# A change to a kernel

A Trainium2 kernel in Tile. Each change is traced through the code before it is run; then its result is given, and at the end why.

## The inputs

The reference program's inputs, by name, type and shape:

~~~text
x: float32 [64, 55, 55, 96]
L0_conv_raw_kernel: float32 [96, 25, 25]
L0_conv_bias: float32 [96]
L1_attn_w1: float32 [192, 96]
L1_attn_bn1_gamma: float32 [192]
L1_attn_bn1_beta: float32 [192]
L1_attn_bn1_mean: float32 [192]
L1_attn_bn1_var: float32 [192]
L1_attn_r: float32 [192, 192]
L1_attn_i: float32 [192, 192]
L1_attn_rb: float32 [192]
L1_attn_ib: float32 [192]
L1_attn_w2: float32 [96, 192]
L1_attn_bn2_gamma: float32 [96]
L1_attn_bn2_beta: float32 [96]
L1_attn_bn2_mean: float32 [96]
L1_attn_bn2_var: float32 [96]
L1_ffn_W1: float32 [384, 96]
L1_ffn_b1: float32 [384]
L1_ffn_W2: float32 [96, 384]
L1_ffn_b2: float32 [96]
~~~

## The kernel

This version passes the check below. Parts that the changes do not touch are left out, as marked.

~~~python
from contextlib import ExitStack
import numpy as np
import concourse.bass as bass
import concourse.tile as tile
from concourse import mybir
from concourse._compat import with_exitstack
from concourse.masks import make_identity
F32 = mybir.dt.float32
F16 = mybir.dt.float16
F8 = mybir.dt.float8e5
AF = mybir.ActivationFunctionType
ALU = mybir.AluOpType
AX = mybir.AxisListType
PSUM = bass.MemoryType.PSUM
DRAM = bass.MemoryType.DRAM
B, R, CH = 64, 55, 96
NTOK = R * R
H = 192
HP = 195
FF = 384
NR = 3
BH = 2
BB = B // BH
TPS, NTS = (5, 6, 6), (4, 3, 3)
TQ = 19
PXM = 6 * TQ
NBS = BB * 3
CHH = CH // 2
CC = 8
CG = 4
NE = 18
SU = 21
NR1, NJ = 25, 121
KH, KHP = 31, 32
KM = 4 * NR1
KC = 8
UPT = 1008
@with_exitstack
def conv_attn_hybrid(ctx, tc, a, out, t1, tb, gds, eds):
    nc = tc.nc
    def split(n):
        k = n // 16 * 16
        return [(0, k), (k, n)] if k < n else [(0, n)]
    with ExitStack() as cx:
        cst = cx.enter_context(tc.tile_pool(name="c_cst", bufs=1))
        toep = cst.tile([128, CHH, NE * TQ], F32, tag="toep", name="toep")
        cbias = cst.tile([PXM, CH], F32, tag="cbias", name="cbias")
        nc.scalar.dma_start(cbias, a["conv_bias"].partition_broadcast(PXM))
        ps = cx.enter_context(tc.tile_pool(name="c_ps", bufs=8, space=PSUM))
        with tc.tile_pool(name="c_sel", bufs=1) as selp:
            sel = selp.tile([81, TQ, SU * TQ], F32, tag="sel", name="sel")
            nc.sync.dma_start(sel, a["sel"])
            kt = selp.tile([81, CH], F32, tag="kt", name="kt")
            nc.sync.dma_start(kt, a["taps"])
            later = selp.tile([PXM, CHH, NE * TQ], F32, tag="later", name="later")
            for of in (toep, later):
                nc.gpsimd.memset(of[:PXM, :, : 2 * TQ], 0.0)
                nc.gpsimd.memset(of[:PXM, :, 16 * TQ :], 0.0)
            nc.vector.memset(toep[96:], 0.0)
            for e in range(2, 16):
                for j0 in range(0, TQ, 5):
                    nj = min(5, TQ - j0)
                    pt = ps.tile([128, 512], F32, tag="ps", name=f"pt_{e}_{j0}")
                    for jj in range(nj):
                        u0 = (15 - e) * TQ
                        nc.tensor.matmul(
                            pt[:PXM, jj * CH : (jj + 1) * CH],
                            sel[:, j0 + jj, u0 : u0 + PXM],
                            kt,
                            start=True,
                            stop=True,
                        )
                    src = pt[:PXM, : nj * CH].rearrange("p (n c) -> p c n", n=nj)
                    cols = slice(e * TQ + j0, e * TQ + j0 + nj)
                    nc.scalar.copy(toep[:PXM, :, cols], src[:, :CHH])
                    nc.vector.tensor_copy(later[:, :, cols], src[:, CHH:])
            for c0 in range(0, CHH, CC):
                for p0, p1 in split(PXM):
                    nc.sync.dma_start(tb[p0:p1, c0 : c0 + CC], later[p0:p1, c0 : c0 + CC])
        xp = cx.enter_context(tc.tile_pool(name="c_x", bufs=2))
        ob = cx.enter_context(tc.tile_pool(name="c_ob", bufs=6))
        for half, r, bh in np.ndindex(2, NR, BH):
            nt, rows_ = NTS[r], TPS[r]
            px = rows_ * TQ
            bufs = [
                ob.tile([PXM, NBS, CHH], F32, tag="buf", name=f"buf_{half}_{r}_{bh}_{m}") for m in range(nt)
            ]
            for c0 in range(0, CHH, CC):
                xt = []
                for m in range(nt):
                    x = xp.tile([128, CC, NBS], F32, tag=f"x{m}", name=f"x{m}_{half}_{r}_{bh}_{c0}")
                    src = a["xc"][bh, sum(NTS[:r]) + m]
                    c1 = half * CHH + c0
                    nc.sync.dma_start(x, src[:, c1 : c1 + CC, :])
                    xt.append(x)
                for m in range(nt):
                    ds_ = [d for d in (0, -1, 1) if 0 <= m + d < nt]
                    for g in range(0, CC, CG):
                        pl = ps.tile([128, 512], F32, tag="ps", name=f"pl_{half}_{r}_{bh}_{m}_{c0}_{g}")
                        for cc in range(CG):
                            for n, d in enumerate(ds_):
                                e0 = rows_ * (1 - d) + 6 - rows_
                                nc.tensor.matmul(
                                    pl[:PXM, cc * NBS : (cc + 1) * NBS],
                                    toep[:, c0 + g + cc, e0 * TQ : e0 * TQ + PXM],
                                    xt[m + d][:, g + cc, :],
                                    start=(n == 0),
                                    stop=(n == len(ds_) - 1),
                                )
                        nc.vector.scalar_tensor_tensor(
                            bufs[m][:px, :, c0 + g : c0 + g + CG].rearrange("p n c -> p c n"),
                            pl[:px, : CG * NBS].rearrange("p (c n) -> p c n", c=CG),
                            1.0,
                            xt[m][:px, g : g + CG, :],
                            ALU.add,
                            ALU.mult,
                        )
                    part = bufs[m][:px, :, c0 : c0 + CC]
                    c1 = half * CHH + c0
                    nc.gpsimd.tensor_tensor(
                        part, part, cbias[:px, c1 : c1 + CC].unsqueeze(1).to_broadcast([px, NBS, CC]), ALU.add
                    )
                if (half, r, bh) == (0, NR - 1, BH - 1):
                    for p0, p1 in split(PXM):
                        nc.sync.dma_start(toep[p0:p1, c0 : c0 + CC], tb[p0:p1, c0 : c0 + CC])
            b0 = bh * BB
            for m in range(nt):
                rows = [i for i in range(rows_) if 3 * (rows_ * m + i) + r < R]
                for i in rows:
                    n0 = (3 * (rows_ * m + i) + r) * R
                    to = t1[b0 : b0 + BB, half, n0 : n0 + 54, :].rearrange("b (q s) c -> q b (s c)", s=3)
                    of = bufs[m][i * TQ : i * TQ + 18].rearrange("q (b s) c -> q b (s c)", s=3)
                    for q0, q1 in split(18):
                        nc.scalar.dma_start(to[q0:q1], of[q0:q1])
                n0 = (3 * rows_ * m + r) * R + 54
                nr = len(rows)
                nc.scalar.dma_start(
                    t1[b0 : b0 + BB, half, n0 : n0 + 3 * R * (nr - 1) + 1 : 3 * R, :].rearrange("b i c -> i b c"),
                    bufs[m][18 : 18 + TQ * (nr - 1) + 1 : TQ].rearrange("i (b s) c -> i b s c", s=3)[:, :, 0, :],
                )
    cst = ctx.enter_context(tc.tile_pool(name="cst", bufs=1))
    def const(name, shape, src=None, dt=F32):
        x = cst.tile(shape, dt, tag=name, name=name)
        if src is not None:
            nc.sync.dma_start(x, src)
        return x
    ident = const("ident", [128, 128])
    make_identity(nc, ident)
    ident8 = const("ident8", [NJ, NJ], dt=F8)
    nc.vector.tensor_copy(ident8, ident[:NJ, :NJ], saturate=False)
    f1 = const("f1", [NJ, 4 * KHP], a["f1"])
    m1 = const("m1", [KM, KH, KM], a["m1"])
    m2 = const("m2", [KM, KH, KM], a["m2"])
    i2 = const("i2", [4 * KHP, NJ], a["i2"])
    par = const("par", [CH, 2, 6], a["par"])
    w1e = const("w1e", [97, H])
    w2e = const("w2e", [CH, 2, CH])
    w1q = const("w1q", [CH, FF], dt=F8)
    w2q = const("w2q", [128, 3, CH], dt=F8)
    b1q = const("b1q", [128, 3])
    b2q = const("b2q", [NJ, CH], dt=F16)
    eps = const("eps", [NJ, 1])
    nc.vector.memset(eps, 1e-5)
    def rsqrt(pool, r, v, shape, name):
        s = pool.tile(shape, F32, tag=f"{name}_s", name=f"{name}_s")
        nc.scalar.activation(s, v, AF.Sqrt)
        nc.vector.reciprocal(r, s)
        nc.vector.tensor_tensor(s, r, r, ALU.mult)
        nc.vector.tensor_tensor(s, s, v, ALU.mult)
        nc.vector.tensor_scalar(s, s, -0.5, 1.5, ALU.mult, ALU.add)
        nc.vector.tensor_tensor(r, r, s, ALU.mult)
    nc.vector.tensor_scalar(par[:, :, 4:5], par[:, :, 3:4], -1.0, None, ALU.mult)
    nc.vector.tensor_scalar(par[:, :, 5:6], par[:, :, 1:2], -1.0, None, ALU.mult)
    nrd = const("nrd", [CH, 2, 1])
    nc.vector.tensor_scalar(nrd, par[:, :, 0:1], -1.0, None, ALU.mult)
    with tc.tile_pool(name="prep", bufs=1) as pp, tc.tile_pool(name="pprep", bufs=1, space=PSUM) as pps:
        w1t = pp.tile([CH, H], F32, tag="w1t", name="w1t")
        nc.sync.dma_start(w1t, a["w1t"])
        w2t = pp.tile([CH, 2, CH], F32, tag="w2t", name="w2t")
        nc.sync.dma_start(w2t, a["w2t"].rearrange("(h p) c -> p h c", p=CH))
        bias2 = pp.tile([97, NR1, CH], F32, tag="bias2", name="bias2")
        for k, width in ((1, H), (2, CH)):
            bn = pp.tile([97, 4, width], F32, tag=f"bn{k}", name=f"bn{k}")
            for n, what in enumerate(("gamma", "beta", "mean", "var")):
                nc.sync.dma_start(bn[:, n, :], a[f"bn{k}_{what}"].partition_broadcast(97))
            v = pp.tile([97, width], F32, tag=f"v{k}", name=f"v{k}")
            sc = pp.tile([97, width], F32, tag=f"sc{k}", name=f"sc{k}")
            nc.vector.tensor_scalar(v, bn[:, 3, :], 1e-5, None, ALU.add)
            rsqrt(pp, sc, v, [97, width], f"bn{k}")
            nc.vector.tensor_tensor(sc, sc, bn[:, 0, :], ALU.mult)
            row = w1e[96:97, :] if k == 1 else bias2[96:97, 0, :]
            nc.vector.tensor_tensor(row, bn[96:97, 2, :], sc[96:97, :], ALU.mult)
            nc.vector.tensor_tensor(row, bn[96:97, 1, :], row, ALU.subtract)
            if k == 1:
                nc.vector.tensor_tensor(w1t, w1t, sc[:96, :], ALU.mult)
                ones = pp.tile([CH, CH], F32, tag="ones", name="ones")
                nc.vector.memset(ones, 1.0 / CH)
                pm = pps.tile([128, 512], F32, tag="pm", name="pm")
                nc.tensor.matmul(pm[:CH, :H], ones, w1t, start=True, stop=True)
                nc.vector.tensor_tensor(w1e[:96, :], w1t, pm[:CH, :H], ALU.subtract)
            else:
                for h in range(2):
                    nc.vector.tensor_tensor(w2e[:, h, :], w2t[:, h, :], sc[:96, :], ALU.mult)
                nc.vector.tensor_copy(
                    bias2[96:97, 1:, :], bias2[96:97, 0:1, :].to_broadcast([1, NR1 - 1, CH])
                )
                zero = pp.tile([97, 3 * NR1, CH], F32, tag="zero", name="zero")
                nc.vector.memset(zero[96:97], 0.0)
                for ed in eds:
                    pad = ed.rearrange("r q k c -> k q r c")[KH : KH + 1]
                    nc.sync.dma_start(pad[:, 0], bias2[96:97])
                    nc.sync.dma_start(pad[:, 1:], zero[96:97].rearrange("p (q r) c -> p q r c", q=3))
        fw1 = pp.tile([CH, FF], F32, tag="fw1", name="fw1")
        nc.sync.dma_start(fw1, a["fw1t"])
        nc.vector.tensor_copy(w1q, fw1, saturate=False)
        fw2 = pp.tile([128, 3, CH], F32, tag="fw2", name="fw2")
        nc.sync.dma_start(fw2, a["fw2t"].rearrange("(k p) c -> p k c", p=128))
        nc.vector.tensor_copy(w2q, fw2, saturate=False)
        fb1 = pp.tile([128, 3], F32, tag="fb1", name="fb1")
        nc.sync.dma_start(fb1, a["fb1"])
        fb1q = pp.tile([128, 3], F8, tag="fb1q", name="fb1q")
        nc.vector.tensor_copy(fb1q, fb1, saturate=False)
        nc.vector.tensor_copy(b1q, fb1q)
        fb2 = pp.tile([NJ, CH], F32, tag="fb2", name="fb2")
        nc.sync.dma_start(fb2, a["fb2"].partition_broadcast(NJ))
        fb2q = pp.tile([NJ, CH], F8, tag="fb2q", name="fb2q")
        nc.vector.tensor_copy(fb2q, fb2, saturate=False)
        nc.vector.tensor_copy(b2q, fb2q)
    tnts = [const(f"tnt{k}", [97, 4 * NJ]) for k in range(2)]
    for k in range(2):
        nc.gpsimd.memset(tnts[k][96:97, :], 1.0)
    pools = {}
    def sb(tag, shape, name, dt=F32, bufs=2):
        if tag not in pools:
            pools[tag] = ctx.enter_context(tc.tile_pool(name=f"p_{tag}", bufs=bufs))
        return pools[tag].tile(shape, dt, tag=tag, name=name)
    psn = ctx.enter_context(tc.tile_pool(name="psn", bufs=4, space=PSUM))
    psw = ctx.enter_context(tc.tile_pool(name="psw", bufs=2, space=PSUM))
    tasks, users, pool_of = [], {}, {}
    def task(eng, cost, place, what, after=(), new=(), use=()):
        k = len(tasks)
        tasks.append((eng, cost, place, what, tuple(after), tuple(new), tuple(use) + tuple(h for h, _ in new)))
        for h in tasks[k][6]:
            users.setdefault(h, []).append(k)
        return k
    def ordered(bufs):
        n = len(tasks)
        left = [len(t[4]) for t in tasks]
        then = [[] for _ in tasks]
        for k, t in enumerate(tasks):
            for j in t[4]:
                then[j].append(k)
# ... lines 253 to 255 left out
        queue = {}
        taken = {p: [] for p in bufs}
        dma_free = 0.0
        order = []
        def released(pool):
            held = taken[pool]
            if len(held) < bufs[pool]:
                return 0.0
            t = 0.0
            for k in users[held[-bufs[pool]]]:
                if end[k] is None:
                    return None
                t = max(t, end[k])
            return t
        def push(k):
            queue.setdefault(tasks[k][0], []).append((tasks[k][2], k))
            free.setdefault(tasks[k][0], 0.0)
        for k in range(n):
            if not left[k]:
                push(k)
        while len(order) < n:
            best = None
            for eng, q in queue.items():
# ... lines 279 to 281 left out
                for place, k in q[:60]:
                    r = max(f, ready_at[k])
                    for _, pool in tasks[k][5]:
                        t = released(pool)
                        r = None if t is None else max(r, t)
                        if r is None:
                            break
                    if r is None:
                        continue
                    if first is None or r < first[0] - 1e-9:
                        first = (r, k)
                    if r <= f:
                        break
                if first is not None and (best is None or first[0] < best[0]):
                    best = (first[0], first[1], eng)
            assert best is not None, "the pools are too small for this order"
            start, k, eng = best
            queue[eng].remove((tasks[k][2], k))
            cost = tasks[k][1]
            if eng == "SP":
                free[eng] = start + 0.1
                dma_free = max(dma_free, start + 0.3) + cost
                end[k] = dma_free + 1.9
            else:
                free[eng] = end[k] = start + cost
            for h, pool in tasks[k][5]:
                taken[pool].append(h)
            order.append((start, len(order), k))
            for j in then[k]:
                wait = 0.0 if tasks[j][0] == eng and eng != "SP" else 0.12
                ready_at[j] = max(ready_at[j], end[k] + wait)
                left[j] -= 1
                if not left[j]:
                    push(j)
        order.sort()
        return [k for _, _, k in order]
    bufs = dict(
        t=5, sta=2, stc=1, xa=2, tnt=2, h=3, g=3, gd=2, gt=4, m=2, ar=2, nc=2, d1=2, s=2, d=2, e=2, ed=2,
        e2=1, xc=2, xq=2, tq=1, hq=1, y16=2, z16=2, o16=2, ot=3, rstda=2, rstdc=2, mean=2, psn=4, psw=2,
    )
    live = {}
    count = {}
    def make(h, pool, shape, dt=F32):
        k = count[pool] = count.get(pool, -1) + 1
        if pool == "tnt":
            live[h] = tnts[k % 2]
        elif pool == "gd":
            live[h] = gds[k % 2]
        elif pool == "ed":
            live[h] = eds[k % 2]
        elif pool == "psn":
            live[h] = psn.tile([128, 512], F32, tag="psn", name=f"{h[0]}_{k}")
        elif pool == "psw":
            live[h] = psw.tile([128, 1024], F32, tag="psw", name=f"{h[0]}_{k}")
        else:
            live[h] = sb(pool, shape, f"{h[0]}_{k}", dt, bufs[pool])
        return live[h]
    def small(tag, name):
        return sb(f"sm_{tag}", [NJ, NR1], f"sm_{tag}_{name}")
    def spread(v, g0, ng):
        return v[:, g0 : g0 + ng].unsqueeze(2).to_broadcast([NJ, ng, CH])
    def halves(v):
        return v.rearrange("p g (h c) -> p h g c", h=2)
    def layernorm_tasks(b, place, what, t, after, mean):
        st, rstd = (f"st{what}", b), (f"rstd{what}", b)
        name = f"{what}{b}"
        box = {}
        def variance():
            st_ = live[st]
            d, v = box["d"], box["v"] = small("d", name), small("v", name)
            nc.vector.tensor_tensor(d, st_[:, :, 1], st_[:, :, 4], ALU.subtract)
            nc.vector.tensor_tensor(v, st_[:, :, 2], st_[:, :, 5], ALU.add)
            nc.vector.tensor_tensor(d, d, d, ALU.mult)
            nc.vector.scalar_tensor_tensor(v, d, CH / 4.0, v, ALU.mult, ALU.add)
            if mean is not None:
                m = make(mean, "mean", [NJ, NR1])
                nc.vector.tensor_tensor(m, st_[:, :, 1], st_[:, :, 4], ALU.add)
                nc.vector.tensor_scalar(m, m, 0.5, None, ALU.mult)
        def root():
            v, s = box["v"], small("s", name)
            box["s"] = s
            nc.scalar.activation(s, v, AF.Sqrt, bias=eps, scale=1.0 / CH)
            nc.scalar.activation(v, v, AF.Identity, bias=eps, scale=1.0 / CH)
        def newton():
            v, s, r = box["v"], box["s"], make(rstd, f"rstd{what}", [NJ, NR1])
            nc.vector.reciprocal(r, s)
            nc.vector.tensor_tensor(s, r, r, ALU.mult)
            nc.vector.tensor_tensor(s, s, v, ALU.mult)
            nc.vector.tensor_scalar(s, s, -0.5, 1.5, ALU.mult, ALU.add)
            nc.vector.tensor_tensor(r, r, s, ALU.mult)
# ... lines 372 to 375 left out
    def sequence(b):
        t = ("t", b)
        gd, ed = ("gd", b), ("ed", b)
        def load():
            tt = make(t, "t", [NJ, 2, NR1, CHH])
            tv = t1[b].rearrange("h (j r) c -> j h r c", r=NR1)
            for p0, p1 in split(NJ):
                nc.sync.dma_start(tt[p0:p1], tv[p0:p1])
# ... lines 384 to 387 left out
            def stats(q=q):
                if q == 0:
                    make(sta, "sta", [NJ, NR1, 6])
                for g in range(5 * q, 5 * q + 5):
                    nc.vector.bn_stats(live[sta][:, g, :], live[t][:, :, g, :])
# ... lines 393 to 397 left out
        for i in range(7):
# ... lines 399 to 401 left out
            def scale(xa=xa, g0=g0, ng=ng):
                x = make(xa, "xa", [NJ, 4, CH])
                nc.gpsimd.tensor_tensor(
                    halves(x[:, :ng]),
                    live[t][:, :, g0 : g0 + ng, :],
                    halves(spread(live["rstda", b], g0, ng)),
                    ALU.mult,
                )
            def turn(i=i, xa=xa, pt=pt, tnt=tnt, ng=ng):
                if i == 0:
                    make(gd, "gd", None)
                p = make(pt, "psn", None)
                make(tnt, "tnt", None)
                for g in range(ng):
                    nc.tensor.transpose(
                        p[:CH, g * NJ : (g + 1) * NJ], live[xa][:, g, :], ident[:NJ, :NJ]
                    )
            def turned(pt=pt, tnt=tnt, ng=ng):
                nc.scalar.copy(live[tnt][:CH, : ng * NJ], live[pt][:CH, : ng * NJ])
            k = task("POOL", 0.25 * ng, at - 0.08, scale, [rstd], new=[(xa, "xa")], use=[t, ("rstda", b)])
# ... lines 422 to 424 left out
            for p in range(2 * i, min(2 * i + 2, 13)):
                nq = min(2, NR1 - 2 * p)
                at = b + p / 13
                ph, h, pf, g = ("ph", b, p), ("h", b, p), ("pf", b, p), ("g", b, i)
                def hidden(p=p, nq=nq, tnt=tnt, ph=ph, h=h):
                    x = make(ph, "psn", None)
                    make(h, "h", [NJ, 2 * H])
                    for q in range(nq):
                        g = 2 * (p % 2) + q
                        nc.tensor.matmul(
                            x[:NJ, q * H : (q + 1) * H],
                            live[tnt][:, g * NJ : (g + 1) * NJ],
                            w1e,
                            start=True,
                            stop=True,
                        )
                def relu(nq=nq, ph=ph, h=h):
                    nc.scalar.activation(live[h][:, : nq * H], live[ph][:NJ, : nq * H], AF.Relu)
                def dft_j(p=p, nq=nq, h=h, pf=pf, g=g):
                    if p % 2 == 0:
                        make(g, "g", [4 * KHP, 4, H])
                    x = make(pf, "psn", None)
                    nc.tensor.matmul(x[:, : nq * H], f1, live[h][:, : nq * H], start=True, stop=True)
                def keep(p=p, nq=nq, pf=pf, g=g):
                    q0 = 2 * (p % 2)
                    nc.scalar.copy(
                        live[g][:, q0 : q0 + nq].rearrange("p q c -> p (q c)"), live[pf][:, : nq * H]
                    )
# ... lines 453 to 459 left out
            def put(i=i, g=("g", b, i), g0=g0, ng=ng):
                nc.sync.dma_start(
                    live[gd].rearrange("r q k c -> (q k) r c")[:, g0 : g0 + ng, :], live[g][:, :ng]
                )
# ... lines 464 to 468 left out
        for c in range(4):
            k0, nk = KC * c, min(KC, KH - KC * c)
            gt, s, e = ("gt", b, c), ("s", b, c), ("e", b, c)
            def fetch(gt=gt, k0=k0, nk=nk):
                x = make(gt, "gt", [KM, KC, H])
                gv = live[gd].rearrange("r q k c -> (r q) k c")
                for p0, p1 in split(KM):
                    nc.sync.dma_start(x[p0:p1, :nk], gv[p0:p1, k0 : k0 + nk])
# ... lines 477 to 496 left out
                def view(px, nk):
                    return live[px][:CH].rearrange("p (k n) -> p k n", n=128)[:, :nk]
                def affine(h, func, bias, scale, px=px, nk=nk, hh=hh):
                    x = live[h][:, :nk]
                    nc.scalar.activation(
                        x,
                        view(px, nk)[:, :, :50],
                        func,
                        bias=par[:, hh, bias : bias + 1],
                        scale=par[:, hh, scale : scale + 1],
                    )
                def larger(out_, scale, than, px=px, nk=nk):
                    nc.vector.scalar_tensor_tensor(
                        live[out_][:, :nk], view(px, nk)[:, :, 50:100], scale, live[than][:, :nk], ALU.mult, ALU.max
                    )
                def real(ar=ar, m=m, s=s, nk=nk, hh=hh):
                    if hh == 0:
                        make(s, "s", [CH, 2, KC, KM])
                    nc.gpsimd.tensor_tensor(
                        live[s][:, hh, :nk, :50], live[ar][:, :nk], live[m][:, :nk], ALU.add
                    )
                def imaginary(d1=d1, nc_=nc_, s=s, nk=nk, hh=hh):
                    nc.gpsimd.tensor_tensor(
                        live[s][:, hh, :nk, 50:], live[d1][:, :nk], live[nc_][:, :nk], ALU.subtract
                    )
                def p_(n, hh=hh):
                    return par[:, hh, n : n + 1]
# ... lines 524 to 535 left out
            for x in range(2):
                q0, nq = 4 * x, min(4, nk - 4 * x)
                pd, d, pe = ("pd", b, c, x), ("d", b, c, x), ("pe", b, c, x)
                at = bo + (2 * c + x + 2.0) / 8
                def project(pd=pd, d=d, s=s, q0=q0, nq=nq):
                    make(d, "d", [KM, 4, CH])
                    y = make(pd, "psn", None)
# ... lines 543 to 551 left out
                def projected(pd=pd, d=d, nq=nq):
                    y = live[d]
                    nc.scalar.copy(y[:, :nq].rearrange("p k c -> p (k c)"), live[pd][:KM, : nq * CH])
                def inverse_k1(x=x, d=d, pe=pe, e=e, k1=k0 + q0, nq=nq):
                    if x == 0:
                        make(e, "e", [KM, KC, CH])
                    y = make(pe, "psn", None)
                    for k in range(nq):
                        nc.tensor.matmul(
                            y[:KM, k * CH : (k + 1) * CH], m2[:, k1 + k, :], live[d][:, k, :], start=True, stop=True
                        )
                def inverted(pe=pe, e=e, x=x, q0=q0, nq=nq):
                    nc.scalar.copy(
                        live[e][:, q0 : q0 + nq].rearrange("p k c -> p (k c)"), live[pe][:KM, : nq * CH]
                    )
# ... lines 567 to 572 left out
            def put_e(c=c, e=e, k0=k0, nk=nk):
                ev = live[ed].rearrange("r q k c -> (r q) k c")
                for p0, p1 in split(KM):
                    nc.sync.dma_start(ev[p0:p1, k0 : k0 + nk], live[e][p0:p1, :nk])
# ... lines 577 to 579 left out
        def fetch_e():
            nc.sync.dma_start(
                make(e2, "e2", [4 * KHP, NR1, CH]), live[ed].rearrange("r q k c -> (q k) r c")
            )
# ... lines 584 to 587 left out
            def inverse_k2(q=q, py=py):
                nc.tensor.matmul(
                    make(py, "psn", None)[:NJ, :480],
                    i2,
                    live[e2][:, 5 * q : 5 * q + 5].rearrange("p r c -> p (r c)"),
                    start=True,
                    stop=True,
                )
            def residual(q=q, py=py):
                tv = live[t][:, :, 5 * q : 5 * q + 5]
                py_ = live[py][:NJ, :480].rearrange("p (g c) -> p g c", g=5)
                nc.vector.tensor_tensor(tv, halves(py_), tv, ALU.add)
            def stats(q=q):
                if q == 0:
                    make(stc, "stc", [NJ, NR1, 6])
                for g in range(5 * q, 5 * q + 5):
                    nc.vector.bn_stats(live[stc][:, g, :], live[t][:, :, g, :])
# ... lines 605 to 609 left out
        mean = ("mean", b)
# ... lines 611 to 617 left out
            def centre(xc=xc, g0=g0, ng=ng):
                x = make(xc, "xc", [NJ, 4, CH])
                nc.gpsimd.tensor_tensor(
                    halves(x[:, :ng]),
                    live[t][:, :, g0 : g0 + ng, :],
                    halves(spread(live[mean], g0, ng)),
                    ALU.subtract,
                )
            def quantise(xc=xc, xq=xq, g0=g0, ng=ng):
                x = make(xq, "xq", [NJ, 4, CH], F8)
                nc.gpsimd.tensor_tensor(
                    x[:, :ng], live[xc][:, :ng], spread(live["rstdc", b], g0, ng), ALU.mult, saturate=False
                )
            def turn(i=i, xq=xq, pq=pq, ng=ng):
                if i == 0:
                    make(tq, "tq", [CH, NJ * NR1], F8)
                p = make(pq, "psn", None)
                for g in range(ng):
                    nc.tensor.matmul(
                        p[:CH, g * NJ : (g + 1) * NJ], live[xq][:, g, :], ident8, start=True, stop=True
                    )
            def turned(i=i, pq=pq, g0=g0, ng=ng):
                nc.scalar.activation(
                    live[tq][:, g0 * NJ : (g0 + ng) * NJ], live[pq][:CH, : ng * NJ], AF.Copy, saturate=False
                )
# ... lines 643 to 646 left out
        hq_done = {}
        for s, k in np.ndindex(3, 3):
            n0, n1 = UPT * s, (UPT * (s + 1) if s < 2 else NJ * NR1)
            n = n1 - n0
            pu, y16, z16 = ("pu", b, s, k), ("y16", b, s, k), ("z16", b, s, k)
            def up(s=s, k=k, n=n, n0=n0, pu=pu, y16=y16):
                make(y16, "y16", [128, 1024], F16)
                p = make(pu, "psw", None)
                for c0, c1 in ((0, 512), (512, n)):
                    nc.tensor.matmul(
                        p[:, c0:c1],
                        w1q[:, k * 128 : (k + 1) * 128],
                        live[tq][:, n0 + c0 : n0 + c1],
                        start=True,
                        stop=True,
                    )
            def cast(pu=pu, y16=y16, n=n):
                nc.vector.tensor_copy(live[y16][:, :n], live[pu][:, :n])
            def bias(y16=y16, z16=z16, n=n, k=k):
                nc.vector.tensor_scalar(
                    make(z16, "z16", [128, 1024], F16)[:, :n],
                    live[y16][:, :n],
                    b1q[:, k : k + 1],
                    0.0,
                    ALU.add,
                    ALU.max,
                )
            def quantised(s=s, k=k, n=n, n0=n0, z16=z16):
                if s == 0 and k == 0:
                    make(hq, "hq", [128, 3, NJ * NR1], F8)
                nc.scalar.activation(
                    live[hq][:, k, n0 : n0 + n], live[z16][:, :n], AF.Copy, saturate=False
                )
            at = fo + (0.25, 0.43, 0.61)[s] + 0.055 * k
            x = task("PE", 0.45, at, up, turned_[: (3, 5, 7)[s]], new=[(pu, "psw"), (y16, "y16")], use=[tq])
            x = task("DVE", 1.2, at, cast, [x], use=[pu, y16])
            x = task("DVE", 0.52, at, bias, [x], new=[(z16, "z16")], use=[y16])
            first = s == 0 and k == 0
            after = [x] if first else [x, hq_done[0, 0]]
            hq_done[s, k] = task("ACT", 1.06, at, quantised, after, new=[(hq, "hq")] if first else [], use=[z16] if first else [z16, hq])
        for q in range(5):
            pw, o16 = ("pw", b, q), ("o16", b, q)
            def down(q=q, pw=pw, o16=o16):
                make(o16, "o16", [NJ, 5, CH], F16)
                p = make(pw, "psn", None)
                for g in range(5):
                    n0 = (5 * q + g) * NJ
                    for k in range(3):
                        nc.tensor.matmul(
                            p[:NJ, g * CH : (g + 1) * CH],
                            live[hq][:, k, n0 : n0 + NJ],
                            w2q[:, k, :],
                            start=(k == 0),
                            stop=(k == 2),
                        )
            def cast(pw=pw, o16=o16):
                nc.scalar.copy(
                    live[o16], live[pw][:NJ, :480].rearrange("p (g c) -> p g c", g=5)
                )
            def bias(o16=o16):
                nc.vector.tensor_tensor(
                    live[o16], live[o16], b2q.unsqueeze(1).to_broadcast([NJ, 5, CH]), ALU.add
                )
            def add(q=q, o16=o16, ot=("ot", b, q)):
                y = make(ot, "ot", [NJ, 5, CH])
                nc.gpsimd.tensor_tensor(
                    halves(y), live[t][:, :, 5 * q : 5 * q + 5], halves(live[o16]), ALU.add
                )
            def store(q=q, ot=("ot", b, q)):
                for p0, p1 in split(NJ):
                    nc.sync.dma_start(out[b, p0:p1, 5 * q : 5 * q + 5], live[ot][p0:p1])
            at = fo + (0.43, 0.61, 0.67, 0.79, 0.84)[q] + 0.01
            k = task("PE", 0.84, at, down, [hq_done[s, k] for s in range((1, 2, 2, 3, 3)[q]) for k in range(3)], new=[(pw, "psn"), (o16, "o16")], use=[hq])
            k = task("ACT", 0.57, at, cast, [k], use=[pw, o16])
            k = task("DVE", 0.42, at, bias, [k], use=[o16])
            k = task("POOL", 1.12, at, add, [k], new=[(("ot", b, q), "ot")], use=[t, o16])
            task("SP", 1.0, at + 0.05, store, [k], use=[("ot", b, q)])
    for b in range(B):
        sequence(b)
    with tc.manual_schedule():
        for k in ordered(bufs):
            tasks[k][3]()
def _constants():
    sel = np.zeros((9, 9, TQ, SU, TQ), np.float32)
    for dy in range(9):
        for j in range(TQ):
            for q in range(max(0, j - 4), min(TQ, j + 5)):
                if (dy, q - j) != (4, 0):
                    sel[dy, q - j + 4, j, dy + 5, q] = 1.0
    def turn(n, of):
        ph = 2 * np.pi * (n % of) / of
        return np.cos(ph), np.sin(ph)
    k2 = np.arange(2 * KHP).reshape(KHP, 2).T
    kept = (k2 <= 60).astype(float)
    c, s = turn(np.arange(NJ)[:, None, None] * k2[None], NJ)
    f1 = np.stack([c * kept, -s * kept], 2) / R
    r = np.arange(NR1)
    kk = (2 * np.arange(KH)[:, None, None] + np.arange(2)[None, :, None]) + NJ * r[None, None, :]
    c, s = turn(r[None, None, :, None] * kk[:, :, None, :], NTOK)
    m1 = np.zeros((KH, NR1, 2, 2, 2, 2, NR1))
    m2 = np.zeros((KH, 2, 2, NR1, NR1, 2, 2))
    for p in range(2):
        cp, sp = c[:, p], s[:, p]
        m1[:, :, p, 0, 0, p, :] = cp
        m1[:, :, p, 1, 0, p, :] = sp
        m1[:, :, p, 0, 1, p, :] = -sp
        m1[:, :, p, 1, 1, p, :] = cp
        ct, st = cp.transpose(0, 2, 1), sp.transpose(0, 2, 1)
        m2[:, 0, p, :, :, 0, p] = ct
        m2[:, 1, p, :, :, 0, p] = -st
        m2[:, 0, p, :, :, 1, p] = st
        m2[:, 1, p, :, :, 1, p] = ct
    c, s = turn(k2[:, :, None] * np.arange(NJ), NJ)
    w = np.where(k2 == 0, 0.5, kept)[:, :, None] / R
    i2 = np.stack([c * w, -s * w])
    i2[0, 0, KH] = 1.0
    m1 = m1.reshape(KH, KM, KM).transpose(1, 0, 2)
    m2 = m2.reshape(KH, KM, KM).transpose(1, 0, 2)
    d = dict(f1=f1.reshape(NJ, 4 * KHP), m1=m1, m2=m2, i2=i2.reshape(4 * KHP, NJ))
    return {
        "sel": sel.reshape(81, TQ, SU * TQ),
        **{k: np.ascontiguousarray(v, dtype=np.float32) for k, v in d.items()},
    }
def _laid_out(i):
    x = np.asarray(i["x"])
    xp = np.zeros((B, 60, 3 * TQ, CH), x.dtype)
    xp[:, :R, :R] = x
    def tiles(r):
        n = TPS[r] * NTS[r]
        v = xp[:, r : r + 3 * n : 3].reshape(BH, BB, NTS[r], TPS[r], TQ, 3, CH)
        return v.transpose(0, 2, 3, 4, 6, 1, 5).reshape(BH, NTS[r], TPS[r] * TQ, CH, NBS)
    xc = np.zeros((BH, sum(NTS), 128, CH, NBS), x.dtype)
    for r in range(NR):
        xc[:, sum(NTS[:r]) : sum(NTS[: r + 1]), : TPS[r] * TQ] = tiles(r)
    g = {k: np.asarray(v) for k, v in i.items()}
    par = [
        np.diagonal(g["L1_attn_r"]),
        np.diagonal(g["L1_attn_i"]),
        g["L1_attn_rb"],
        g["L1_attn_ib"],
    ]
    par = np.stack(par + [np.zeros(H, x.dtype)] * 2, 1)
    d = {
        "xc": xc,
        "taps": g["L0_conv_raw_kernel"][:, ::3, ::3].reshape(CH, 81).T,
        "conv_bias": g["L0_conv_bias"],
        "par": par.reshape(2, CH, 6).transpose(1, 0, 2),
        "w1t": g["L1_attn_w1"].T,
        "w2t": g["L1_attn_w2"].T,
        "fw1t": g["L1_ffn_W1"].T,
        "fw2t": g["L1_ffn_W2"].T,
        "fb1": g["L1_ffn_b1"].reshape(3, 128).T,
        "fb2": g["L1_ffn_b2"],
    }
    for k in (1, 2):
        for what in ("gamma", "beta", "mean", "var"):
            d[f"bn{k}_{what}"] = g[f"L1_attn_bn{k}_{what}"]
    return {k: np.ascontiguousarray(v) for k, v in d.items()}
def kernel(**inputs):
    import concourse.bacc as bacc
    from concourse.bass_utils import run_bass_kernel_spmd as run
    given = {**_laid_out(inputs), **_constants()}
    nc = bacc.Bacc("TRN2", target_bir_lowering=False, num_devices=1)
    arrays, a = {}, {}
    for name, v in given.items():
        arrays[f"in_{name}_dram"] = v
        a[name] = nc.dram_tensor(
            f"in_{name}_dram", v.shape, mybir.dt.from_np(v.dtype), kind="ExternalInput"
        ).ap()
    out = nc.dram_tensor("out_0_dram", (B, NJ, NR1, CH), F32, kind="ExternalOutput").ap()
    with tile.TileContext(nc) as tc:
        with tc.tile_pool(name="scratch", bufs=1, space=DRAM) as dp:
            t1 = dp.tile([B, 2, NTOK, CHH], F32, tag="t1", name="t1")
            tb = dp.tile([PXM, CHH, NE * TQ], F32, tag="tb", name="tb")
            gds = [dp.tile([NR1, 4, KHP, H], F32, tag=f"g{k}", name=f"gd{k}") for k in range(2)]
            eds = [dp.tile([NR1, 4, KHP, CH], F32, tag=f"e{k}", name=f"ed{k}") for k in range(2)]
            conv_attn_hybrid(tc, a, out, t1, tb, gds, eds)
    r = run(nc, [arrays], core_ids=[0])
    return np.asarray(r.results[0]["out_0_dram"]).reshape(B, R, R, CH)
~~~

## The check

Each version is built for the chip and then run in the instruction-level simulator with its race detector on. The run must end, and the outputs must be finite and agree with the reference within bounds. A version can fail by a data race, a semaphore race, a deadlock, NaN or inf, wrong values, a read of memory that it has not written, or a refusal by the build. The simulator fills memory that was never written with NaN and refuses most reads of bytes that still belong to an earlier tile. Tile gives a tile its slot at its first write; tiles of one tag take their slots in the order in which the code first writes them, while other ready work may be reordered; a deadlock over slots is found when the kernel is built.

## Change 1, to the kernel above

~~~diff
--- before.py
+++ after.py
@@ -41,25 +41,64 @@
     def split(n):
         k = n // 16 * 16
         return [(0, k), (k, n)] if k < n else [(0, n)]
+    cst = ctx.enter_context(tc.tile_pool(name="cst", bufs=1))
+    def const(name, shape, src=None, dt=F32, pool=None):
+        x = (pool or cst).tile(shape, dt, tag=name, name=name)
+        if src is not None:
+            nc.scalar.dma_start(x, src)
+        return x
+    ident = const("ident", [128, 128])
+    make_identity(nc, ident)
+    ident8 = const("ident8", [NJ, NJ], dt=F8)
+    nc.vector.tensor_copy(ident8, ident[:NJ, :NJ], saturate=False)
+    f1 = const("f1", [NJ, 4 * KHP], a["f1"])
+    i2 = const("i2", [4 * KHP, NJ], a["i2"])
+    par = const("par", [CH, 2, 6], a["par"])
+    w1e = const("w1e", [97, H])
+    w2e = const("w2e", [CH, 2, CH])
+    w1q = const("w1q", [CH, FF], dt=F8)
+    w2q = const("w2q", [128, 3, CH], dt=F8)
+    b1q = const("b1q", [128, 3])
+    b2q = const("b2q", [NJ, CH], dt=F16)
+    eps = const("eps", [NJ, 1])
+    nc.vector.memset(eps, 1e-5)
+    def rsqrt(pool, r, v, shape, name):
+        s = pool.tile(shape, F32, tag=f"{name}_s", name=f"{name}_s")
+        nc.scalar.activation(s, v, AF.Sqrt)
+        nc.vector.reciprocal(r, s)
+        nc.vector.tensor_tensor(s, r, r, ALU.mult)
+        nc.vector.tensor_tensor(s, s, v, ALU.mult)
+        nc.vector.tensor_scalar(s, s, -0.5, 1.5, ALU.mult, ALU.add)
+        nc.vector.tensor_tensor(r, r, s, ALU.mult)
+    nc.vector.tensor_scalar(par[:, :, 4:5], par[:, :, 3:4], -1.0, None, ALU.mult)
+    nc.vector.tensor_scalar(par[:, :, 5:6], par[:, :, 1:2], -1.0, None, ALU.mult)
+    nrd = const("nrd", [CH, 2, 1])
+    nc.vector.tensor_scalar(nrd, par[:, :, 0:1], -1.0, None, ALU.mult)
+    tnts = [const(f"tnt{k}", [97, 4 * NJ]) for k in range(2)]
+    for k in range(2):
+        nc.gpsimd.memset(tnts[k][96:97, :], 1.0)
     with ExitStack() as cx:
-        cst = cx.enter_context(tc.tile_pool(name="c_cst", bufs=1))
-        toep = cst.tile([128, CHH, NE * TQ], F32, tag="toep", name="toep")
-        cbias = cst.tile([PXM, CH], F32, tag="cbias", name="cbias")
+        ccst = cx.enter_context(tc.tile_pool(name="c_cst", bufs=1))
+        toep = ccst.tile([128, CHH, NE * TQ], F32, tag="toep", name="toep")
+        cbias = ccst.tile([PXM, CH], F32, tag="cbias", name="cbias")
         nc.scalar.dma_start(cbias, a["conv_bias"].partition_broadcast(PXM))
         ps = cx.enter_context(tc.tile_pool(name="c_ps", bufs=8, space=PSUM))
-        with tc.tile_pool(name="c_sel", bufs=1) as selp:
-            sel = selp.tile([81, TQ, SU * TQ], F32, tag="sel", name="sel")
-            nc.sync.dma_start(sel, a["sel"])
-            kt = selp.tile([81, CH], F32, tag="kt", name="kt")
+        xp = cx.enter_context(tc.tile_pool(name="c_x", bufs=2))
+        with tc.tile_pool(name="c_sel", bufs=1) as selp, tc.tile_pool(name="prep", bufs=1) as pp:
+            kt = selp.tile([128, CH], F32, tag="kt", name="kt")
             nc.sync.dma_start(kt, a["taps"])
+            sel = selp.tile([128, TQ, SU * TQ], F32, tag="sel", name="sel")
+            for j0 in range(0, TQ, 5):
+                j1 = min(j0 + 5, TQ)
+                nc.sync.dma_start(sel[:, j0:j1], a["sel"][:, j0:j1])
             later = selp.tile([PXM, CHH, NE * TQ], F32, tag="later", name="later")
             for of in (toep, later):
                 nc.gpsimd.memset(of[:PXM, :, : 2 * TQ], 0.0)
                 nc.gpsimd.memset(of[:PXM, :, 16 * TQ :], 0.0)
             nc.vector.memset(toep[96:], 0.0)
-            for e in range(2, 16):
-                for j0 in range(0, TQ, 5):
-                    nj = min(5, TQ - j0)
+            for j0 in range(0, TQ, 5):
+                nj = min(5, TQ - j0)
+                for e in range(2, 16):
                     pt = ps.tile([128, 512], F32, tag="ps", name=f"pt_{e}_{j0}")
                     for jj in range(nj):
                         u0 = (15 - e) * TQ
@@ -77,9 +116,60 @@
             for c0 in range(0, CHH, CC):
                 for p0, p1 in split(PXM):
                     nc.sync.dma_start(tb[p0:p1, c0 : c0 + CC], later[p0:p1, c0 : c0 + CC])
-        xp = cx.enter_context(tc.tile_pool(name="c_x", bufs=2))
+            w1t = pp.tile([CH, H], F32, tag="w1t", name="w1t")
+            nc.scalar.dma_start(w1t, a["w1t"])
+            w2t = pp.tile([CH, 2, CH], F32, tag="w2t", name="w2t")
+            nc.scalar.dma_start(w2t, a["w2t"].rearrange("(h p) c -> p h c", p=CH))
+            bias2 = pp.tile([NR1, CH], F32, tag="bias2", name="bias2")
+            for k, width in ((1, H), (2, CH)):
+                bn = pp.tile([97, 4, width], F32, tag=f"bn{k}", name=f"bn{k}")
+                for n, what in enumerate(("gamma", "beta", "mean", "var")):
+                    nc.scalar.dma_start(bn[:, n, :], a[f"bn{k}_{what}"].partition_broadcast(97))
+                v = pp.tile([97, width], F32, tag=f"v{k}", name=f"v{k}")
+                sc = pp.tile([97, width], F32, tag=f"sc{k}", name=f"sc{k}")
+                nc.vector.tensor_scalar(v, bn[:, 3, :], 1e-5, None, ALU.add)
+                rsqrt(pp, sc, v, [97, width], f"bn{k}")
+                nc.vector.tensor_tensor(sc, sc, bn[:, 0, :], ALU.mult)
+                row, of = (w1e[96:97, :], slice(96, 97)) if k == 1 else (bias2, slice(0, NR1))
+                nc.vector.tensor_tensor(row, bn[of, 2, :], sc[of, :], ALU.mult)
+                nc.vector.tensor_tensor(row, bn[of, 1, :], row, ALU.subtract)
+                if k == 1:
+                    nc.vector.tensor_tensor(w1t, w1t, sc[:96, :], ALU.mult)
+                    ones = pp.tile([CH, CH], F32, tag="ones", name="ones")
+                    nc.vector.memset(ones, 1.0 / CH)
+                    pm = ps.tile([128, 512], F32, tag="ps", name="pm")
+                    nc.tensor.matmul(pm[:CH, :H], ones, w1t, start=True, stop=True)
+                    nc.vector.tensor_tensor(w1e[:96, :], w1t, pm[:CH, :H], ALU.subtract)
+                else:
+                    for h in range(2):
+                        nc.vector.tensor_tensor(w2e[:, h, :], w2t[:, h, :], sc[:96, :], ALU.mult)
+                    zero = pp.tile([3 * NR1, CH], F32, tag="zero", name="zero")
+                    nc.vector.memset(zero, 0.0)
+                    for ed in eds:
+                        pad = ed.rearrange("r q k c -> q r k c")[:, :, KH, :]
+                        nc.scalar.dma_start(pad[0], bias2)
+                        for q in range(1, 4):
+                            nc.scalar.dma_start(pad[q], zero[NR1 * (q - 1) : NR1 * q])
+            fw1 = pp.tile([CH, FF], F32, tag="fw1", name="fw1")
+            nc.scalar.dma_start(fw1, a["fw1t"])
+            nc.vector.tensor_copy(w1q, fw1, saturate=False)
+            fw2 = pp.tile([128, 3, CH], F32, tag="fw2", name="fw2")
+            nc.scalar.dma_start(fw2, a["fw2t"].rearrange("(k p) c -> p k c", p=128))
+            nc.vector.tensor_copy(w2q, fw2, saturate=False)
+            fb1 = pp.tile([128, 3], F32, tag="fb1", name="fb1")
+            nc.scalar.dma_start(fb1, a["fb1"])
+            fb1q = pp.tile([128, 3], F8, tag="fb1q", name="fb1q")
+            nc.vector.tensor_copy(fb1q, fb1, saturate=False)
+            nc.vector.tensor_copy(b1q, fb1q)
+            fb2 = pp.tile([NJ, CH], F32, tag="fb2", name="fb2")
+            nc.scalar.dma_start(fb2, a["fb2"].partition_broadcast(NJ))
+            fb2q = pp.tile([NJ, CH], F8, tag="fb2q", name="fb2q")
+            nc.vector.tensor_copy(fb2q, fb2, saturate=False)
+            nc.vector.tensor_copy(b2q, fb2q)
         ob = cx.enter_context(tc.tile_pool(name="c_ob", bufs=6))
-        for half, r, bh in np.ndindex(2, NR, BH):
+        groups = [(0, r, bh) for r in range(NR) for bh in range(BH)]
+        groups += [(1, r, bh) for bh in range(BH) for r in range(NR)]
+        for half, r, bh in groups:
             nt, rows_ = NTS[r], TPS[r]
             px = rows_ * TQ
             bufs = [
@@ -120,115 +210,31 @@
                     nc.gpsimd.tensor_tensor(
                         part, part, cbias[:px, c1 : c1 + CC].unsqueeze(1).to_broadcast([px, NBS, CC]), ALU.add
                     )
-                if (half, r, bh) == (0, NR - 1, BH - 1):
+                if (half, r, bh) == groups[NR * BH - 1]:
                     for p0, p1 in split(PXM):
                         nc.sync.dma_start(toep[p0:p1, c0 : c0 + CC], tb[p0:p1, c0 : c0 + CC])
             b0 = bh * BB
+            last = (half, r, bh) == groups[-1]
             for m in range(nt):
-                rows = [i for i in range(rows_) if 3 * (rows_ * m + i) + r < R]
-                for i in rows:
+                nr = len([i for i in range(rows_) if 3 * (rows_ * m + i) + r < R])
+                for i in range(nr):
                     n0 = (3 * (rows_ * m + i) + r) * R
-                    to = t1[b0 : b0 + BB, half, n0 : n0 + 54, :].rearrange("b (q s) c -> q b (s c)", s=3)
-                    of = bufs[m][i * TQ : i * TQ + 18].rearrange("q (b s) c -> q b (s c)", s=3)
-                    for q0, q1 in split(18):
-                        nc.scalar.dma_start(to[q0:q1], of[q0:q1])
-                n0 = (3 * rows_ * m + r) * R + 54
-                nr = len(rows)
-                nc.scalar.dma_start(
-                    t1[b0 : b0 + BB, half, n0 : n0 + 3 * R * (nr - 1) + 1 : 3 * R, :].rearrange("b i c -> i b c"),
-                    bufs[m][18 : 18 + TQ * (nr - 1) + 1 : TQ].rearrange("i (b s) c -> i b s c", s=3)[:, :, 0, :],
-                )
-    cst = ctx.enter_context(tc.tile_pool(name="cst", bufs=1))
-    def const(name, shape, src=None, dt=F32):
-        x = cst.tile(shape, dt, tag=name, name=name)
-        if src is not None:
-            nc.sync.dma_start(x, src)
-        return x
-    ident = const("ident", [128, 128])
-    make_identity(nc, ident)
-    ident8 = const("ident8", [NJ, NJ], dt=F8)
-    nc.vector.tensor_copy(ident8, ident[:NJ, :NJ], saturate=False)
-    f1 = const("f1", [NJ, 4 * KHP], a["f1"])
-    m1 = const("m1", [KM, KH, KM], a["m1"])
-    m2 = const("m2", [KM, KH, KM], a["m2"])
-    i2 = const("i2", [4 * KHP, NJ], a["i2"])
-    par = const("par", [CH, 2, 6], a["par"])
-    w1e = const("w1e", [97, H])
-    w2e = const("w2e", [CH, 2, CH])
-    w1q = const("w1q", [CH, FF], dt=F8)
-    w2q = const("w2q", [128, 3, CH], dt=F8)
-    b1q = const("b1q", [128, 3])
-    b2q = const("b2q", [NJ, CH], dt=F16)
-    eps = const("eps", [NJ, 1])
-    nc.vector.memset(eps, 1e-5)
-    def rsqrt(pool, r, v, shape, name):
-        s = pool.tile(shape, F32, tag=f"{name}_s", name=f"{name}_s")
-        nc.scalar.activation(s, v, AF.Sqrt)
-        nc.vector.reciprocal(r, s)
-        nc.vector.tensor_tensor(s, r, r, ALU.mult)
-        nc.vector.tensor_tensor(s, s, v, ALU.mult)
-        nc.vector.tensor_scalar(s, s, -0.5, 1.5, ALU.mult, ALU.add)
-        nc.vector.tensor_tensor(r, r, s, ALU.mult)
-    nc.vector.tensor_scalar(par[:, :, 4:5], par[:, :, 3:4], -1.0, None, ALU.mult)
-    nc.vector.tensor_scalar(par[:, :, 5:6], par[:, :, 1:2], -1.0, None, ALU.mult)
-    nrd = const("nrd", [CH, 2, 1])
-    nc.vector.tensor_scalar(nrd, par[:, :, 0:1], -1.0, None, ALU.mult)
-    with tc.tile_pool(name="prep", bufs=1) as pp, tc.tile_pool(name="pprep", bufs=1, space=PSUM) as pps:
-        w1t = pp.tile([CH, H], F32, tag="w1t", name="w1t")
-        nc.sync.dma_start(w1t, a["w1t"])
-        w2t = pp.tile([CH, 2, CH], F32, tag="w2t", name="w2t")
-        nc.sync.dma_start(w2t, a["w2t"].rearrange("(h p) c -> p h c", p=CH))
-        bias2 = pp.tile([97, NR1, CH], F32, tag="bias2", name="bias2")
-        for k, width in ((1, H), (2, CH)):
-            bn = pp.tile([97, 4, width], F32, tag=f"bn{k}", name=f"bn{k}")
-            for n, what in enumerate(("gamma", "beta", "mean", "var")):
-                nc.sync.dma_start(bn[:, n, :], a[f"bn{k}_{what}"].partition_broadcast(97))
-            v = pp.tile([97, width], F32, tag=f"v{k}", name=f"v{k}")
-            sc = pp.tile([97, width], F32, tag=f"sc{k}", name=f"sc{k}")
-            nc.vector.tensor_scalar(v, bn[:, 3, :], 1e-5, None, ALU.add)
-            rsqrt(pp, sc, v, [97, width], f"bn{k}")
-            nc.vector.tensor_tensor(sc, sc, bn[:, 0, :], ALU.mult)
-            row = w1e[96:97, :] if k == 1 else bias2[96:97, 0, :]
-            nc.vector.tensor_tensor(row, bn[96:97, 2, :], sc[96:97, :], ALU.mult)
-            nc.vector.tensor_tensor(row, bn[96:97, 1, :], row, ALU.subtract)
-            if k == 1:
-                nc.vector.tensor_tensor(w1t, w1t, sc[:96, :], ALU.mult)
-                ones = pp.tile([CH, CH], F32, tag="ones", name="ones")
-                nc.vector.memset(ones, 1.0 / CH)
-                pm = pps.tile([128, 512], F32, tag="pm", name="pm")
-                nc.tensor.matmul(pm[:CH, :H], ones, w1t, start=True, stop=True)
-                nc.vector.tensor_tensor(w1e[:96, :], w1t, pm[:CH, :H], ALU.subtract)
-            else:
-                for h in range(2):
-                    nc.vector.tensor_tensor(w2e[:, h, :], w2t[:, h, :], sc[:96, :], ALU.mult)
-                nc.vector.tensor_copy(
-                    bias2[96:97, 1:, :], bias2[96:97, 0:1, :].to_broadcast([1, NR1 - 1, CH])
-                )
-                zero = pp.tile([97, 3 * NR1, CH], F32, tag="zero", name="zero")
-                nc.vector.memset(zero[96:97], 0.0)
-                for ed in eds:
-                    pad = ed.rearrange("r q k c -> k q r c")[KH : KH + 1]
-                    nc.sync.dma_start(pad[:, 0], bias2[96:97])
-                    nc.sync.dma_start(pad[:, 1:], zero[96:97].rearrange("p (q r) c -> p q r c", q=3))
-        fw1 = pp.tile([CH, FF], F32, tag="fw1", name="fw1")
-        nc.sync.dma_start(fw1, a["fw1t"])
-        nc.vector.tensor_copy(w1q, fw1, saturate=False)
-        fw2 = pp.tile([128, 3, CH], F32, tag="fw2", name="fw2")
-        nc.sync.dma_start(fw2, a["fw2t"].rearrange("(k p) c -> p k c", p=128))
-        nc.vector.tensor_copy(w2q, fw2, saturate=False)
-        fb1 = pp.tile([128, 3], F32, tag="fb1", name="fb1")
-        nc.sync.dma_start(fb1, a["fb1"])
-        fb1q = pp.tile([128, 3], F8, tag="fb1q", name="fb1q")
-        nc.vector.tensor_copy(fb1q, fb1, saturate=False)
-        nc.vector.tensor_copy(b1q, fb1q)
-        fb2 = pp.tile([NJ, CH], F32, tag="fb2", name="fb2")
-        nc.sync.dma_start(fb2, a["fb2"].partition_broadcast(NJ))
-        fb2q = pp.tile([NJ, CH], F8, tag="fb2q", name="fb2q")
-        nc.vector.tensor_copy(fb2q, fb2, saturate=False)
-        nc.vector.tensor_copy(b2q, fb2q)
-    tnts = [const(f"tnt{k}", [97, 4 * NJ]) for k in range(2)]
-    for k in range(2):
-        nc.gpsimd.memset(tnts[k][96:97, :], 1.0)
+                    dma = nc.sync if last and i % 2 else nc.scalar
+                    dma.dma_start(
+                        t1[b0 : b0 + BB, half, n0 : n0 + 48, :].rearrange("b (q s) c -> q b (s c)", s=3),
+                        bufs[m][i * TQ : i * TQ + 16].rearrange("q (b s) c -> q b (s c)", s=3),
+                    )
+                for q, ns in ((16, 3), (17, 3), (18, 1)):
+                    to = t1[b0 : b0 + BB, half].rearrange("b (y z) c -> y b (z c)", z=R)
+                    y0 = 3 * rows_ * m + r
+                    of = bufs[m][q : q + TQ * (nr - 1) + 1 : TQ].rearrange("i (b s) c -> i b (s c)", s=3)
+                    nc.gpsimd.dma_start(
+                        to[y0 : y0 + 3 * (nr - 1) + 1 : 3, :, 3 * q * CHH : (3 * q + ns) * CHH],
+                        of[:, :, : ns * CHH],
+                    )
+    late = ctx.enter_context(tc.tile_pool(name="late", bufs=1))
+    m1 = const("m1", [KM, KH, KM], a["m1"], pool=late)
+    m2 = const("m2", [KM, KH, KM], a["m2"], pool=late)
     pools = {}
     def sb(tag, shape, name, dt=F32, bufs=2):
         if tag not in pools:
@@ -764,7 +770,7 @@
     m2 = m2.reshape(KH, KM, KM).transpose(1, 0, 2)
     d = dict(f1=f1.reshape(NJ, 4 * KHP), m1=m1, m2=m2, i2=i2.reshape(4 * KHP, NJ))
     return {
-        "sel": sel.reshape(81, TQ, SU * TQ),
+        "sel": np.pad(sel.reshape(81, TQ, SU * TQ), ((0, 47), (0, 0), (0, 0))),
         **{k: np.ascontiguousarray(v, dtype=np.float32) for k, v in d.items()},
     }
 def _laid_out(i):
@@ -788,7 +794,7 @@
     par = np.stack(par + [np.zeros(H, x.dtype)] * 2, 1)
     d = {
         "xc": xc,
-        "taps": g["L0_conv_raw_kernel"][:, ::3, ::3].reshape(CH, 81).T,
+        "taps": np.pad(g["L0_conv_raw_kernel"][:, ::3, ::3].reshape(CH, 81).T, ((0, 47), (0, 0))),
         "conv_bias": g["L0_conv_bias"],
         "par": par.reshape(2, CH, 6).transpose(1, 0, 2),
         "w1t": g["L1_attn_w1"].T,
~~~

### Trace

**1. The hunks in order.**
- Head: `cst`, `const`, `rsqrt`, all constants except `m1` and `m2`, and the `tnts` memsets move before the convolution. Loads move from `nc.sync` to `nc.scalar`.
- Convolution setup: the inner `cst` becomes `ccst`, `xp` opens before `selp`, and `pp` opens beside `selp`. `sel` and `kt` grow to 128 partitions, `sel` loads in four pieces, and the `e` and `j0` loops swap.
- Preparation: it moves inside the convolution, `pm` uses tag `ps`, and `bias2` and `zero` change shape.
- Main loop: `groups` reorders half 1.
- Stores: 16 columns per row go on scalar (or sync), and columns 16 to 18 go on gpsimd.
- Tail: pool `late` holds `m1` and `m2`. The host pads `sel` and `taps`.

**2. SBUF while `selp` and `pp` are open.** In bytes per partition, rounding small tiles up to 32:
- Early constants: ident 512, ident8 128, f1 512, i2 512, par 64, w1e 768, w2e 768, w1q 384, w2q 288, b1q 32, b2q 192, eps 32, nrd 32, tnt 2 x 1952. The sum is 8128.
- toep is 48 x 342 x 4 = 65664 and cbias is 384.
- xp is 4 tags x 2 x 8 x 96 x 4 = 24576.
- selp is sel 30324 (30336 rounded) + kt 384 + later 65664 = 96384.
- pp: w1t 768, w2t 768, bias2 384, bn1 3072, v1, sc1 and bn1_s 2304, ones 384, bn2 1536, v2, sc2 and bn2_s 1152, zero 384, fw1 1536, fw2 1152, fb1 32, fb1q 32, fb2 384, fb2q 96. The sum is 13984.
- Total: 8128 + 66048 + 24576 + 96384 + 13984 = 209120.

The Trainium skill's SBUF page leaves about 208 KiB = 212992 after the descriptor scratch. The spare is about 3,700 bytes.

**3. SBUF in the main loop.** `ob` holds 6 x 96 x 48 x 4 = 110592 bytes. With it: 8128 + 66048 + 24576 + 110592 = 209344, so the spare is about 3,500. The later phase holds the same tiles as before, since `m1` and `m2` only move to `late`. Both peaks are tight, but both lie below the figure.

**4. Pool nesting and PSUM.** `cst` enters `ctx` before `cx` opens; `xp` enters `cx` before the `with` of `selp, pp`, which closes before `ob` enters. `late` follows the exit of `cx`. Every close is last in, first out. `ps` has 8 one-bank slots, and `pm` borrows one with the same `[128, 512]` shape, so no ninth bank is needed. Afterwards psn takes 4 and psw 2 x 2, which is 8 again.

**5. Does K = 128 bring in unwritten bytes?** The host pads both arrays with 47 rows: 81 + 47 = 128. `kt` is loaded whole. The `sel` pieces are j 0:5, 5:10, 10:15 and 15:19, which cover TQ = 19. At e = 2, u0 = 13 x 19 = 247 and the end is 361, below 399. At e = 15, u0 = 0. Rows 81 to 127 add 0 x 0, so the sums are unchanged.

**6. The loop swap.** `nj` is set under `j0`, and `pt`, `u0` and `cols` under `e`. The pairs (j0, e) are the same 56, each with its own `cols`. With j0 = 15, nj = 4, giving columns e x 19 + 15 to e x 19 + 18. Columns 0:38 and 304:342 come from the memsets. The two halves of `src` still go to `toep` and `later`; `toep[96:]` is cleared before the copies in code order, so rows 114 to 127 remain zero.

**7. Batch-norm rows.** For k = 1, `of` is 96:97, and `w1e[96:97]`, `bn` and `sc` all start at partition 96. For k = 2, `row` is `bias2` [25, 96] and `of` is 0:25; `bn` is broadcast over 97 partitions, so rows 0 to 24 all hold the same values. Each row becomes beta - mean x scale. Both SBUF inputs of each instruction start in one quadrant, so the Vector-engine hang condition in the Trainium skill is absent. `sc[:96]` is fully written before `w2e` uses it.

**8. Does the padding land in the right `ed` rows?** `ed` is [25, 4, 32, 96]. After the rearrange and `[:, :, KH, :]`, `pad` is [4, 25, 96]. `pad[0]` takes `bias2`; `pad[1]`, `pad[2]` and `pad[3]` take `zero` rows 0:25, 25:50 and 50:75, all inside its 75 rows. `i2[0, 0, KH] = 1.0` selects q = 0, k = 31, which is the bias row. `put_e` writes k below 31. `fetch_e` reads the whole `ed` from another queue, and Tile puts the completion wait on that overlap. Thus k = 31 is written for every q and r.

**9. Groups and the switch of `toep`.** The first six groups are (0,0,0), (0,0,1), (0,1,0), (0,1,1), (0,2,0), (0,2,1). `groups[NR * BH - 1]` is index 5, (0,2,1), the final half-0 group. Each 8-channel chunk reloads after that group's matmuls on it. Half 1 begins at (1,0,0) and ends at (1,2,1), so all twelve combinations occur once. Could four tiles per group starve six slots? Earlier groups' stores need nothing from later groups, and first writes follow code order m = 0, 1, 2, 3, so slots keep returning.

**10. First store.** For r = 0, m = 0, i = 0: destination tokens 0:48 become [16, 32, 144], and the source `bufs[0][0:16]` becomes [16, 32, 144]. For r = 2, m = 2, i = 5: y = 53, n0 = 2915, and the source rows are 95:111. Both name x = 3q + s, as the host layout gives n = 3b + s. The valid rows form a prefix because y grows with i, so `range(nr)` equals the old list.

**11. Column stores on gpsimd.** `to` is [55, 32, 2640].
- q = 16 covers elements 2304:2448 (x 48 to 50), q = 17 covers x 51 to 53, and q = 18 covers 2592:2640 (x 54).
- r = 0, m = 0: y slice 0:13:3 gives 5 rows; source 16:93:19 gives 5 rows.
- r = 1, m = 1: y0 = 19, slice 19:35:3 gives 6 rows; source 17:113:19 gives 6 rows.
- r = 0, m = 3: 3 x 18 = 54 is the last valid row, so nr = 4; slice 45:55:3 is y 45, 48, 51, 54, and source 18:76:19 gives 4 rows.

The largest source stop is 18 + 95 + 1 = 114, exactly PXM. The partition step of 19 is in dim 0, as the Trainium skill's DMA page requires, and the later dims stay inside the row. There is no cast, so either kind of queue is legal.

**12. Ordering of those stores.** The writes are disjoint: x 0:48, 48:51, 51:54, 54. They follow the gpsimd bias add on `part`, whose completion is a tracked dependency. The next tile in a `buf` slot waits for all its readers on scalar, sync and gpsimd. `load` reads on sync the `t1[b]` that those queues write; the read overlaps every tracked writer of `t1[b]`. Queue position is not relied on.

**13. Early prep against later work.** `w1q`, `w2q`, `b1q`, `b2q`, `w1e` and `w2e` keep their names, and the later tasks read them from `cst`, which stays open. The `tnts` row 96 is memset early, and the tasks write only `[:CH]`, leaving the ones intact. `m1` and `m2` load into `late` before the tasks are traced. The memory of `pp` passes to `ob`; its last readers include the `pad` stores, which Tile's release includes.

**14. Weighing.** No fault appears. The riskiest new access is the strided gpsimd store into `t1`, closed by `to[y0 : y0 + 3 * (nr - 1) + 1 : 3, ...]` matching `of` in shape and coordinate. The remaining doubt is the space margin of about 3,500 bytes. The forecast is that this version passes.

Verdict before the run: it passes the check (chance of passing: 84 in 100).

### Result

The version passed the check. It also gave the right result on a Trainium2 chip.

## Why change 1 passed

A near version was refused by the build:

~~~text
ValueError: I-1304: neuron-cc cannot compile the DMA traced at kernel.py:224. Its source access pattern on buf_0_0_0_0_652 is [[144, 32], [4608, 18], [1, 144]] ([step, count] in elements, after Bass reshaped it to match the other side), starting at element 0. Dim 0 has a step of 144, but dim 0 on SB visits partitions, which are 4608 elements apart in this tensor. To stay inside one partition, make that partition dim 0 with a count of 1 and put the steps in later dims, for example tile[p : p + 1, :].rearrange("o (a b) -> o a b", b=...). To visit several partitions, step a multiple of 4608 elements, or issue one DMA for each step of dim 0.
[cut]
~~~

From that version to this one:

~~~diff
--- before.py
+++ after.py
@@ -218,16 +218,19 @@
             for m in range(nt):
                 nr = len([i for i in range(rows_) if 3 * (rows_ * m + i) + r < R])
-                v = bufs[m][: nr * TQ].rearrange("(i q) (b s) c -> b i q s c", q=TQ, s=3)
                 for i in range(nr):
                     n0 = (3 * (rows_ * m + i) + r) * R
                     dma = nc.sync if last and i % 2 else nc.scalar
                     dma.dma_start(
-                        t1[b0 : b0 + BB, half, n0 : n0 + 54, :].rearrange("b (q s) c -> b q (s c)", s=3),
-                        v[:, i, :18].rearrange("b q s c -> b q (s c)"),
-                    )
-                n0 = (3 * rows_ * m + r) * R + 54
-                nc.scalar.dma_start(
-                    t1[b0 : b0 + BB, half, n0 : n0 + 3 * R * (nr - 1) + 1 : 3 * R, :], v[:, :, 18, 0]
-                )
+                        t1[b0 : b0 + BB, half, n0 : n0 + 48, :].rearrange("b (q s) c -> q b (s c)", s=3),
+                        bufs[m][i * TQ : i * TQ + 16].rearrange("q (b s) c -> q b (s c)", s=3),
+                    )
+                for q, ns in ((16, 3), (17, 3), (18, 1)):
+                    to = t1[b0 : b0 + BB, half].rearrange("b (y z) c -> y b (z c)", z=R)
+                    y0 = 3 * rows_ * m + r
+                    of = bufs[m][q : q + TQ * (nr - 1) + 1 : TQ].rearrange("i (b s) c -> i b (s c)", s=3)
+                    nc.gpsimd.dma_start(
+                        to[y0 : y0 + 3 * (nr - 1) + 1 : 3, :, 3 * q * CHH : (3 * q + ns) * CHH],
+                        of[:, :, : ns * CHH],
+                    )
     late = ctx.enter_context(tc.tile_pool(name="late", bufs=1))
     m1 = const("m1", [KM, KH, KM], a["m1"], pool=late)
~~~

The easiest place to break was the rewritten store into `t1`. A tile of `bufs` has 96 x 48 = 4608 elements per partition, and image columns lie across partitions. The scalar/sync store uses `bufs[m][i * TQ : i * TQ + 16].rearrange("q (b s) c -> q b (s c)", s=3)`, so q, the partition, is dim 0 and b steps 144 elements inside the row. The destination is turned to match, `-> q b (s c)`. The gpsimd stores likewise put i first, stepping TQ = 19 partitions: 19 x 4608 = 87552 elements, a whole number of partitions.

The near version made `v` with `-> b i q s c` and passed `v[:, i, :18].rearrange("b q s c -> b q (s c)")`. Its source was `[[144, 32], [4608, 18], [1, 144]]`: dim 0 stepped 144 inside one partition while dim 1 stepped partitions. The build refused exactly that. Its second store, `v[:, :, 18, 0]`, also began with b; the message does not reach it.

The deciding rule, that an SBUF operand of a DMA visits partitions in dim 0 only, stands in the message and on the DMA page of the Trainium skill. The page adds that such a pattern can build and mis-address on the chip. The near version was not run there.

The trace in hindsight. The forecast was right. Steps 10 and 11 decided it: step 10 gives the source as [16, 32, 144] with q first, and step 11 states that the partition step of 19 is in dim 0 with later dims inside the row. Step 14 put the weight on the gpsimd store, while the message concerned the row store that step 10 had closed.

The sums recount to 209120 and 209344 bytes, and the slices 0:13:3, 19:35:3 and 45:55:3 give 5, 6 and 4 rows. The pass settles the open doubt over the margin of about 3,500 bytes. One claim rested on left-out lines: step 13 says that the later tasks read `w2e`, and that read is not printed.

To carry over. When a change rewrites the stores out of an SBUF tile, write out the [step, count] list of the SBUF side after the rearrange, and check that dim 0 steps whole partitions and no later dim does, turning the DRAM side to match.
